# A change to a kernel

A Trainium2 kernel in raw Bass. Each change is traced through the code before it is run; then its result is given, and at the end why.

## The inputs

The reference program's inputs, by name, type and shape:

~~~text
x: float32 [2, 2048, 512]
ctx_1024: float32 [2, 77, 512]
mask_BxSxS2_ik1: int32 [2, 2048, 77]
L0_xattn_gamma: float32 [512]
L0_xattn_beta: float32 [512]
L0_ffn_qw: float32 [512, 512]
L0_ffn_qb: float32 [512]
L0_ffn_kw: float32 [512, 128]
L0_ffn_kb: float32 [128]
L0_ffn_vw: float32 [512, 128]
L0_ffn_vb: float32 [128]
L0_ffn_ow: float32 [512, 512]
L0_ffn_ob: float32 [512]
L0_ffn_gate_w: float32 [512, 8]
L0_ffn_w1: float32 [8, 512, 1024]
L0_ffn_w2: float32 [8, 1024, 512]
L0_ffn_norm1_w: float32 [512]
L0_ffn_norm2_w: float32 [512]
~~~

## The kernel

This version passes the check below. Parts that the changes do not touch are left out, as marked.

~~~python
from contextlib import ExitStack
import concourse.bass as bass
from concourse import mybir
F32 = mybir.dt.float32
F32R = mybir.dt.float32r
I32 = mybir.dt.int32
U32 = mybir.dt.uint32
ALU = mybir.AluOpType
ACT = mybir.ActivationFunctionType
AXX = mybir.AxisListType.X
P = 128
B, S, D = 2, 2048, 512
N = B * S
CT = 77
DK = D // P
H, KV, HD = 16, 4, 32
G = H // KV
CH = 512
TT = CH // P
NC = N // CH
# ... lines 21 to 28 stand in the diff
class Scope:
    taken = set()
# ... lines 31 to 37 left out
    def sb(self, name, shape, dt=F32):
        return self.stack.enter_context(self.nc.sbuf_tensor(f"{self.tag}_{name}", shape, dt))
    def ps(self, name, shape, dt=F32):
        return self.stack.enter_context(self.nc.psum_tensor(f"{self.tag}_{name}", shape, dt))
    def sem(self, name):
        handle = self.stack.enter_context(self.nc.semaphore(f"{self.tag}_{name}"))
        assert handle.num not in self.taken, "too many semaphores"
        self.taken.add(handle.num)
        return handle
# ... lines 47 to 59 left out
def over_rows(ap, rows=P):
    return ap.rearrange("(a n) -> a n", a=1).broadcast_to((rows, ap.shape[0]))
def phase_project(nc, x, ctx, mask, gamma, beta, qw, qb, kw, kb, vw, vb, ob, x1_d, y_d, qh_d, ql_d, kh_d, kl_d, v_d):
# ... lines 63 to 65 left out
    with Scope(nc, "p1") as s:
# ... lines 67 to 86 left out
        x1 = s.sb("x1", [P, TT, D])
# ... lines 88 to 98 left out
        rstd = s.sb("rstd", [P, 3, TT])
        half = s.sb("half", [P, TT])
# ... lines 101 to 127 left out
        x1_st, y_st, qa_st, qb_st, k_st, v_st = (s.sem(n) for n in ("x1_st", "y_st", "qa_st", "qb_st", "k_st", "v_st"))
        gate_sem = s.sem("gate")
        block = s.block()
        def gate(eng):
            eng.sem_inc(gate_sem, 1)
        @block.sync
        def _(sp):
            def load(c):
                sp.dma_start(X[:], x[bass.ds(c, 1)].rearrange("a (t p) d -> p (a t) d", p=P)).then_inc(x_in, 16)
                sp.dma_start(MK[:], mask[bass.ds(c, 1)].rearrange("a (t p) n -> p (a t) n", p=P)).then_inc(mask_in, 16)
            def hold(sem, n):
                sp.wait_ge(sem, n)
                gate(sp)
# ... lines 141 to 230 left out
        def _(act):
# ... lines 232 to 250 left out
            def exps(c, first=False):
# ... lines 252 to 255 left out
                for t in range(TT):
                    nc.scalar.activation(pr[:, t, :], lg[:, t, :], ACT.Exp, bias=nmx[:, t:t + 1],
                                         accum_out=psum_e[:, t:t + 1]).then_inc(pr_made, 1)
# ... lines 259 to 442 left out
        def _(pe):
# ... lines 444 to 517 left out
            with pe.Fori(2, NC) as i:
                chunk(i)
            transposes(NC - 1, y, y_made, y_tr, yl_made)
# ... lines 521 to 527 stand in the diff
    ORDER = [[BASE[kt] + EXTRA[g].get(kt, "") for kt in range(KT)] for g in range(KV)]
# ... lines 529 to 542 left out
    ROUTES, PLACED = 2 * TT + 3, 18
    ZR = 4
    NZ = E * CAP // (P * ZR)
# ... lines 546 to 550 left out
    MULTI = [n for n, tiles in enumerate(GROUPS) if len(tiles) > 1]
    GROUP_OF = {t: n for n, tiles in enumerate(GROUPS) for t in tiles}
    assert len(MULTI) % 2 == 0 and sum("".join(BASE).count(x) for x in "D") == NS
    def added(tile):
# ... lines 555 to 561 left out
    def slots(first, last):
# ... lines 563 to 590 left out
    with Scope(nc, "p2") as s:
        ident = s.sb("ident", [P, P])
        ones = s.sb("ones", [P, P])
        before = s.sb("before", [P, P])
        ow_hi = s.sb("ow_hi", [P, KV, D], F32R)
        ow_lo = s.sb("ow_lo", [P, KV, D], F32R)
        norm_row = s.sb("norm_row", [P, D])
        gw = s.sb("gw", [P, DK, 32])
        fold = s.sb("fold", [P, E])
        iota_e = s.sb("iota_e", [P, E])
        ecap = s.sb("ecap", [P, E])
        KS = s.sb("KS", [98, KV, S], F32R)
        QS = s.sb("QS", [98, KV, G, CH], F32R)
        VS = s.sb("VS", [P, KV, KT, HD])
        PR = s.sb("PR", [P, 6, G, CH])
        PP = s.sb("PP", [P, 2, G, CH])
        mxp = s.sb("mxp", [P, TT * G, S // CH])
        mxv = s.sb("mxv", [P, TT, G])
        mhl = s.sb("mhl", [P, TT, 2, G], F32R)
        mrow = s.sb("mrow", [2 * G, CH], F32R)
# ... lines 611 to 626 stand in the diff
        oh = s.sb("oh", [P, 2, TT, E])
        sel = s.sb("sel", [P, TT, E])
        sigm = s.sb("sigm", [P, TT, 2])
        wsum = s.sb("wsum", [P, TT])
        prefix = s.sb("prefix", [P, TT, E])
        base = s.sb("base", [P, TT + 1, E])
        room = s.sb("room", [P, TT, E])
# ... lines 634 to 641 stand in the diff
        ps_pv = s.ps("ps_pv", [P, CH])
        ps_den = s.ps("ps_den", [P, CH])
        (const_in, ident_made, const_made, owh_made, owl_made, zero_made, zero_st) = (
            s.sem(n) for n in ("const_in", "ident_made", "const_made", "owh_made", "owl_made", "zero_made", "zero_st"))
# ... lines 646 to 648 left out
        a_mm, a_read, mxv_made, mh_made, ml_made = (s.sem(n) for n in ("a_mm", "a_read", "mxv_made", "mh_made", "ml_made"))
        sc_mm, ex_made, add_made, pv_mm, den_mm = (s.sem(n) for n in ("sc_mm", "ex_made", "add_made", "pv_mm", "den_mm"))
# ... lines 651 to 657 stand in the diff
            eng.sem_inc(gate_sem, 1)
        def unit(c, g):
            return KV * c + g
        def per_expert(ap):
            return ap.rearrange("p (a e) -> p a e", a=1).broadcast_to((P, TT, E))
        @block.sync
        def _(sp):
            def hold(sem, n):
                sp.wait_ge(sem, n)
                gate(sp)
            def load(c, g):
                row = c // CB * CB
                heads = slice(G * HD * g, G * HD * (g + 1))
                for part, src in ((0, qh_d), (1, qh_d), (2, ql_d)):
                    sp.dma_start(f32(QS[32 * part:32 * part + 32, g, :, :]),
                                 src[bass.ds(c, 1), heads, :].rearrange("a (j d) q -> d (a j) q", d=HD)).then_inc(q_in[g], 16)
                for part, src in ((0, kh_d), (1, kl_d), (2, kh_d)):
                    sp.dma_start(f32(KS[32 * part:32 * part + 32, g, :]).rearrange("d (n q) -> d n q", n=CB),
                                 src[bass.ds(row, CB), HD * g:HD * (g + 1), :].rearrange("n d q -> d n q")).then_inc(q_in[g], 16)
                sp.dma_start(VS[:, g, :, :].rearrange("p (n t) d -> p n t d", n=CB),
# ... lines 678 to 701 stand in the diff
                    if g == 0 and not first:
                        load_y(c - 1)
                    if first:
                        with sp.Fori(NZ // KV * g, NZ // KV * (g + 1)) as i:
# ... lines 706 to 713 stand in the diff
                        hold(sc_mm, NSC * (unit(c, g) + 1))
                        hold(pv_mm, KT * (unit(c, g) + 1))
                        load(nxt, g)
            load(0, 0)
            ow_raw = PR[:, 0, :, :]
            sp.dma_start(ow_raw, ow.rearrange("(g p) n -> p g n", p=P)).then_inc(const_in, 16)
            sp.dma_start(norm_row[:], over_rows(norm1)).then_inc(const_in, 16)
            sp.wait_ge(dve_const, 1)
            sp.dma_start(gw[:, :, 0:E], gate_w.rearrange("(k p) e -> p k e", p=P)).then_inc(const_in, 16)
            for g in range(1, KV):
                load(0, g)
# ... lines 725 to 742 stand in the diff
            nc.gpsimd.memset(ones[:], 1.0).then_inc(const_made, 1)
            nc.gpsimd.memset(half[:], -0.5).then_inc(const_made, 1)
            nc.gpsimd.memset(base[:, TT, :], 0.0).then_inc(const_made, 1)
            for e in range(E):
                nc.gpsimd.memset(iota_e[:, e:e + 1], float(e)).then_inc(const_made, 1)
                nc.gpsimd.memset(ecap[:, e:e + 1], float(e * CAP)).then_inc(const_made, 1)
# ... lines 749 to 758 stand in the diff
                buf = MULTI.index(group) % 2
                if k == 1:
                    m = MULTI.index(group)
                    if m >= 2:
                        pool.wait_ge(den_mm, NS * u + MULTI[m - 2] + 1)
                    elif not first:
                        pool.wait_ge(den_mm, NS * (u - 1) + MULTI[m - 2] + 1)
                    pool.wait_ge(ex_made, NSC * u + G * (tile + 1))
                    nc.gpsimd.tensor_tensor(PP[:, buf, :, :], PR[:, tile_at(u, tile - 1), :, :], PR[:, tile_at(u, tile), :, :], ALU.add).then_inc(add_made, 1)
                else:
                    pool.wait_ge(ex_made, NSC * u + G * (tile + 1))
                    pool.wait_ge(add_made, len(ADDS) * u + n)
                    nc.gpsimd.tensor_tensor(PP[:, buf, :, :], PP[:, buf, :, :], PR[:, tile_at(u, tile), :, :], ALU.add).then_inc(add_made, 1)
# ... lines 772 to 777 left out
            def step(c, k):
                pool.wait_ge(placed, PLACED * c + k)
# ... lines 780 to 785 left out
            def rank(c, read):
# ... lines 787 to 796 left out
                nc.gpsimd.tensor_scalar(room[:], prefix[:], float(CAP), None, ALU.is_lt).then_inc(placed, 1)
                step(c, 9)
                nc.gpsimd.tensor_tensor(prefix[:], prefix[:], per_expert(ecap[:]), ALU.add).then_inc(placed, 1)
                step(c, 10)
                for m, of in enumerate((prefix, room)):
                    nc.gpsimd.tensor_tensor(prod[:, m, :, :, :], oh[:], of[:].rearrange("p (a t) e -> p a t e", a=1).broadcast_to((P, 2, TT, E)), ALU.mult).then_inc(placed, 1)
            def finish(c):
                pool.wait_ge(summed, c + 1)
# ... lines 805 to 820 stand in the diff
            def send(c, ns):
                pool.wait_ge(placed, PLACED * (c + 1))
                gate(pool)
# ... lines 824 to 830 stand in the diff
                    for n in range(len(ADDS)):
                        add(unit(c, g), n, first and g == 0)
# ... lines 833 to 857 left out
        def _(act):
# ... lines 859 to 884 left out
            def squares(c, t, projected):
# ... lines 886 to 892 stand in the diff
                act.wait_ge(exp_made, 2 * c + 1)
# ... lines 894 to 926 left out
        def _(dve):
# ... lines 928 to 930 left out
            def maximum(u, a, at):
                count, bank = at
# ... lines 933 to 943 left out
            def maxima_split(u, at, first=False):
                count, bank = at
# ... lines 946 to 954 left out
            def attend(u):
                dve.wait_ge(inverted, TT * u + TT)
                dve.wait_ge(pvs_made, u + 1)
                nc.vector.tensor_tensor(ps_den[:], pvs[:], ps_den[:], ALU.mult).then_inc(att_made, 1)
# ... lines 959 to 962 left out
            def project_out(c, t, at):
                count, bank = at
# ... lines 965 to 974 stand in the diff
                dve.wait_ge(a_mm, count + 1)
                nc.vector.tensor_copy(srT[:, t, :, :], ps_a[:, bank, :].rearrange("p (k n) -> p k n", k=DK)).then_inc(a_read, 1)
# ... lines 977 to 983 stand in the diff
                if c > 0:
                    dve.wait_ge(placed, PLACED * c)
                nc.vector.tensor_scalar(lgt[:], ps_a[:, bank, 0:TT * E].rearrange("p (t e) -> p t e", t=TT), 17.5, None, ALU.min).then_inc(a_read, 1)
            def top_two(c, read):
                dve.wait_ge(a_read, read)
                gate(dve)
                for t in range(TT):
                    nc.vector.max(top[:, t, :], lgt[:, t, :]).then_inc(route, 1)
            def top_indices(c):
                dve.wait_ge(route, ROUTES * c + TT)
                gate(dve)
                for t in range(TT):
# ... lines 996 to 1005 stand in the diff
            def invert_sigmoids(c):
                dve.wait_ge(exp_made, 2 * c + 2)
                nc.vector.reciprocal(sigm[:], sigm[:]).then_inc(inv_made, 1)
            def invert_sums(c):
                dve.wait_ge(placed, PLACED * c + 2)
                nc.vector.reciprocal(wsum[:], wsum[:]).then_inc(inv_made, 1)
            def ranks_out(c, at):
                count, bank = at
                dve.wait_ge(a_mm, count + 1)
                nc.vector.tensor_copy(rk[:], ps_a[:, bank, 0:2 * TT * E].rearrange("p (m t e) -> p m t e", m=2, t=TT)).then_inc(a_read, 1)
# ... lines 1016 to 1075 left out
            maxima_split(0, (NA + EARLY, (NA + EARLY) % AK), first=True)
            for g in range(KV):
# ... lines 1078 to 1083 stand in the diff
            for c in range(1, NC - 1):
                body(c)
            body(NC - 1, last=True)
            for part in range(TT):
# ... lines 1088 to 1107 left out
        def _(pe):
            def take(at):
                count, bank = at
# ... lines 1111 to 1113 left out
            def score_maxima(g, a, at):
                t, j, kb = a // (G * CB), a // CB % G, a % CB
                bank = take(at)
                nc.tensor.matmul(ps_a[:, bank, :], QS[0:96, g, j, t * P:(t + 1) * P], KS[0:96, g, kb * CH:(kb + 1) * CH],
                                 start=True, stop=True).then_inc(a_mm, 1)
            def maxima_transposed(u, at):
                bank = take(at)
# ... lines 1121 to 1136 left out
            def denominators(u, n):
                tiles = GROUPS[n]
                if len(tiles) > 1:
                    pe.wait_ge(add_made, len(ADDS) * u + added(tiles[-1]))
                    src = PP[:, MULTI.index(n) % 2, :, :]
                else:
                    pe.wait_ge(ex_made, NSC * u + G * (tiles[0] + 1))
                    src = PR[:, tile_at(u, tiles[0]), :, :]
# ... lines 1145 to 1148 left out
            def project_out(c, t, at):
                bank = take(at)
# ... lines 1151 to 1157 left out
            def rows_transposed(c, t, at):
                bank = take(at)
# ... lines 1160 to 1163 left out
            def logits(c, at, rows_read):
                bank = take(at)
                pe.wait_ge(a_read, rows_read)
                for k in range(DK):
                    last = nc.tensor.matmul(ps_a[32 * k:32 * (k + 1), bank, :], gw[:, k, :], srT[:, :, k, :], start=True, stop=True)
                last.then_inc(a_mm, 1)
            def logits_summed(c, at, quarters_read):
# ... lines 1171 to 1177 stand in the diff
                pe.wait_ge(sel_made, c + 1)
                nc.tensor.matmul(ps_a[:, bank, 0:TT * E], before[:], sel[:].rearrange("p t e -> p (t e)"), start=True, stop=True)
                nc.tensor.matmul(ps_a[:, bank, TT * E:2 * TT * E], ones[:], sel[:].rearrange("p t e -> p (t e)"), start=True, stop=True).then_inc(a_mm, 1)
# ... lines 1181 to 1241 left out
            pe.wait_ge(q_in[1], 96)
            for a in range(EARLY):
                score_maxima(1, a, (NA + a, (NA + a) % AK))
            pe.wait_ge(ident_made, 2)
            maxima_transposed(0, (NA + EARLY, (NA + EARLY) % AK))
            pe.wait_ge(const_made, 4 + 2 * E)
            pe.wait_ge(dve_const, 2)
            pe.wait_ge(fold_made, DK - 1)
            pe.wait_ge(owl_made, KV)
            body(0, first=True)
            for c in range(1, NC - 1):
# ... lines 1253 to 1260 left out
            for t in range(TT):
                rows_transposed(NC - 1, t, (TAIL + TT + t, (TAIL + TT + t) % AK))
# ... lines 1263 to 1288 stand in the diff
        hh = s.sb("hh", [P, 2, FK, WB * P], F32R)
        hl = s.sb("hl", [P, 2, FK, WB * P], F32R)
        YE = s.sb("YE", [P, 2, D])
        ps_t = s.ps("ps_t", [P, 2, CH])
        ps_h = s.ps("ps_h", [P, HB + 1, CH])
        ps_y = s.ps("ps_y", [P, 2, CH])
        ident_made = s.sem("ident_made")
        w1_in, w2_in, w1h_made, w1l_made, w2h_made, w2l_made = (s.sem(n) for n in ("w1_in", "w2_in", "w1h_made", "w1l_made", "w2h_made", "w2l_made"))
# ... lines 1297 to 1303 stand in the diff
        def hold(eng, sem, n):
# ... lines 1305 to 1311 stand in the diff
        def _(sp):
            def load_block(e, b):
# ... lines 1314 to 1325 stand in the diff
                        hold(sp, w1l_made, DK * (e + 1))
                        load_w1(e + 1)
                    if not last and b == 1:
                        hold(sp, w2l_made, FK * (e + 1))
                        load_w2(e + 1)
            load_w1(0)
# ... lines 1332 to 1360 stand in the diff
                act.wait_ge(w1_in, 16 * e + 16)
                if not (isinstance(e, int) and e == 0):
                    act.wait_ge(h_mm, FK * NB * e)
                for k in range(DK):
                    nc.scalar.activation(w1h[:, k, :], w1_raw[:, k, :], ACT.Copy).then_inc(w1h_made, 1)
            def split_w2(e, ks):
                if 0 in ks:
                    act.wait_ge(w2_in, 16 * e + 16)
# ... lines 1369 to 1411 left out
        def _(dve):
            def split_w1(e):
                for k in range(DK):
                    dve.wait_ge(w1h_made, DK * e + k + 1)
                    nc.vector.tensor_tensor(w1l[:, k, :], w1_raw[:, k, :], f32(w1h[:, k, :]), ALU.subtract).then_inc(w1l_made, 1)
            def split_w2(e, ks):
# ... lines 1418 to 1426 stand in the diff
            def hidden_low(e, b, with_w2=False, last=False):
                n = TILES[b] * P
                m = NB * e + b
                for f in range(FK):
                    dve.wait_ge(hh_made, FK * m + f + 1)
                    nc.vector.tensor_tensor(hl[:, b % 2, f, 0:n], hf[:, f % 2, 0:n], f32(hh[:, b % 2, f, 0:n]), ALU.subtract).then_inc(hl_made, 1)
                    if f in BETWEEN and not last:
# ... lines 1434 to 1460 stand in the diff
        @block.tensor
        def _(pe):
            def transposes(e, b, ks, first=False):
                m = NB * e + b
                if 0 in ks:
                    pe.wait_ge(xe_in[b % 2], 16 * (NB // 2 * e + b // 2) + 16)
                for k in ks:
# ... lines 1468 to 1502 left out
            def body(e, first=False, last=False):
                for b in range(NB):
# ... lines 1505 to 1507 left out
                    elif not first:
                        down(e - 1, NB - 1)
# ... lines 1510 to 1512 left out
            with pe.Fori(1, E - 1) as e:
                body(e)
            body(E - 1, last=True)
            down(E - 1, NB - 1)
# ... lines 1517 to 1591 stand in the diff
            for i in range(2):
# ... lines 1593 to 1645 stand in the diff
def kernel(**inputs):
# ... lines 1647 to 1658 left out
~~~

## The check

Each version is built for the chip and then run in the instruction-level simulator with its race detector on. The run must end, and the outputs must be finite and agree with the reference within bounds. A version can fail by a data race, a semaphore race, a deadlock, NaN or inf, wrong values, a read of memory that it has not written, or a refusal by the build. The simulator fills memory that was never written with NaN and refuses most reads of bytes that still belong to an earlier tile.

## Change 1, to the kernel above

~~~diff
--- before.py
+++ after.py
@@ -21,8 +21,9 @@
 CB = S // CH
 KT = S // P
 E, F = 8, 1024
+TOKEN, EXPERTS, WEIGHTS, DX = D, D + 1, D + 3, D + 16
 CAP = int(1.25 * N * 2 / E)
-KEEP = 1
+PRE = 4
 NEG = -9e15
 LN_EPS = 1e-5
 RMS_EPS = 1e-6
@@ -521,7 +522,7 @@
             for n in range(NM):
                 project(NC - 1, n)
             values_transposed(NC - 1)
-def phase_attend(nc, y_d, qh_d, ql_d, kh_d, kl_d, v_d, ow, norm1, gate_w, src_d, xe_d, slot_d, wt_d):
+def phase_attend(nc, y_d, qh_d, ql_d, kh_d, kl_d, v_d, ow, norm1, gate_w, src_d, xe_d):
     BASE = ["VABBABAB", "AVABAABBAB", "AVABABBAB", "VABBBAABA", "DABBABAAB", "ABBAVVBAB", "BAABBABV", "VAABABBAB",
             "VABAABBAB", "VVAABABBAB", "VAABBABABAV", "DABABBAAB", "ADABBAABB", "ABADABABAB", "ABBABABAVVVM", "BABBAABAD"]
     EXTRA = {0: {11: "O", 13: "O", 15: "O"}, 1: {1: "O", 10: "R", 11: "R", 12: "R", 13: "R"}, 2: {0: "L", 1: "N", 8: "K"}, 3: {}}
@@ -611,16 +612,14 @@
         pvs = s.sb("pvs", [P, CH])
         at_hi = s.sb("at_hi", [P, KV, CH], F32R)
         at_lo = s.sb("at_lo", [P, KV, CH], F32R)
-        SR = s.sb("SR", [P, 2, TT, D])
+        SR = s.sb("SR", [P, 2, TT, DX])
         srT = s.sb("srT", [P, TT, DK, P])
         sq = s.sb("sq", [P, D])
         ss = s.sb("ss", [P, TT])
         sv = s.sb("sv", [P, TT])
         sr_rstd = s.sb("sr_rstd", [P, TT])
         half = s.sb("half", [P, TT])
-        lgq = s.sb("lgq", [P, CH])
         lgt = s.sb("lgt", [P, TT, E])
-        topf = s.sb("topf", [P, TT, 2])
         top = s.sb("top", [P, TT, 8])
         topi = s.sb("topi", [P, TT, 8], U32)
         rk = s.sb("rk", [P, 2, TT, E])
@@ -634,8 +633,10 @@
         prod = s.sb("prod", [P, 2, 2, TT, E])
         chosen = s.sb("chosen", [P, 2, 2, TT])
         far = s.sb("far", [P, 2, TT])
-        place = s.sb("place", [P, 2, 2, TT])
-        places = s.sb("places", [P, 2, 2, TT], I32)
+        place = s.sb("place", [P, 2, TT])
+        places = s.sb("places", [P, 2, TT], I32)
+        number = s.sb("number", [P, 2, TT], I32)
+        token = s.sb("token", [P, TT])
         wt = s.sb("wt", [P, 2, TT])
         ps_a = s.ps("ps_a", [P, AK, CH])
         ps_b = s.ps("ps_b", [P, BK, CH])
@@ -651,7 +652,7 @@
         pvs_made, att_made, ath_made, atl_made = (s.sem(n) for n in ("pvs_made", "att_made", "ath_made", "atl_made"))
         y_in, ss_made, sv_made, rstd_made, sr_made = (s.sem(n) for n in ("y_in", "ss_made", "sv_made", "rstd_made", "sr_made"))
         fold_made, route, sel_made, exp_made, inv_made, placed, summed = (s.sem(n) for n in ("fold_made", "route", "sel_made", "exp_made", "inv_made", "placed", "summed"))
-        src_st, slot_st, wt_st, sent, gate_sem = (s.sem(n) for n in ("src_st", "slot_st", "wt_st", "sent", "gate"))
+        src_st, sent, numbered, gate_sem = (s.sem(n) for n in ("src_st", "sent", "numbered", "gate"))
         dve_const, inverted = s.sem("dve_const"), s.sem("inverted")
         block = s.block()
         def gate(eng):
@@ -678,24 +679,20 @@
                              v_d[bass.ds(row, CB), :, HD * g:HD * (g + 1)].rearrange("n (t p) d -> p n t d", p=P)).then_inc(v_in[g], 16)
             def load_y(c):
                 if c == 0:
-                    sp.wait_ge(zero_st, 16 * NZ)
+                    sp.wait_ge(zero_st, 16 * (NZ + 1))
                 elif c >= 2:
                     sp.wait_ge(sent, 16 * 2 * TT * (c - 1))
                     gate(sp)
                     sp.wait_ge(src_st, 16 * (c - 1))
                 gate(sp)
-                sp.dma_start(SR[:, c % 2], y_d[bass.ds(c, 1)].rearrange("a (t p) d -> p (a t) d", p=P)).then_inc(y_in, 16)
+                sp.dma_start(SR[:, c % 2, :, 0:D], y_d[bass.ds(c, 1)].rearrange("a (t p) d -> p (a t) d", p=P)).then_inc(y_in, 16)
             def maxima_to(g, read):
                 hold(a_read, read)
                 sp.dma_start(f32(QS[96:97, g, :, :]), f32(mrow[0:G, :])).then_inc(m_in, 16)
                 sp.dma_start(f32(QS[97:98, g, :, :]), f32(mrow[G:2 * G, :])).then_inc(m_in, 16)
             def store_src(c):
                 hold(sr_made, TT * c + TT)
-                sp.dma_start(src_d[bass.ds(c, 1)].rearrange("a (t p) d -> p (a t) d", p=P), SR[:, c % 2]).then_inc(src_st, 16)
-            def store_slots(c):
-                hold(placed, PLACED * (c + 1))
-                sp.dma_start(slot_d[bass.ds(c, 1)].rearrange("a p n -> p (a n)"), places[:, 1, :, :].rearrange("p k t -> p (k t)")).then_inc(slot_st, 16)
-                sp.dma_start(wt_d[bass.ds(c, 1)].rearrange("a p n -> p (a n)"), wt[:].rearrange("p k t -> p (k t)")).then_inc(wt_st, 16)
+                sp.dma_start(src_d[c].rearrange("(t p) d -> p t d", p=P), SR[:, c % 2, :, 0:D]).then_inc(src_st, 16)
             def body(c, first=False, last=False):
                 nxt = None if last else (c + 1)
                 for g in range(KV):
@@ -706,8 +703,6 @@
                             sp.dma_start(xe_rows[bass.ds(i, 1)].rearrange("a p n -> p (a n)"), zeros).then_inc(zero_st, 16)
                     if g == 2 and not first:
                         store_src(c - 1)
-                    if g == 3 and not first:
-                        store_slots(c - 1)
                     if not (last and g == KV - 1):
                         maxima_to((g + 1) % KV, m_slot(c, g) + 1)
                     if not last:
@@ -725,18 +720,18 @@
             zeros = SR[:, 0].rearrange("p t d -> p (t d)")
             xe_rows = xe_d.rearrange("(n p r) d -> n p (r d)", p=P, r=ZR)
             maxima_to(0, START)
-            hold(zero_made, 1)
+            hold(zero_made, 3)
+            sp.dma_start(src_d[NC].rearrange("(t p) d -> p t d", p=P), SR[:, 0, :, 0:D]).then_inc(zero_st, 16)
             body(0, first=True)
             for i in range(1, NC - 1):
                 body(i)
             body(NC - 1, last=True)
             load_y(NC - 1)
             store_src(NC - 1)
-            store_slots(NC - 1)
-            for sem in (src_st, slot_st, wt_st, y_in):
+            for sem in (src_st, y_in):
                 sp.wait_ge(sem, 16 * NC)
             sp.wait_ge(sent, 16 * 2 * TT * NC)
-            sp.wait_ge(zero_st, 16 * NZ)
+            sp.wait_ge(zero_st, 16 * (NZ + 1))
         @block.gpsimd
         def _(pool):
             make_identity(nc, pool, ident, ident_made)
@@ -749,10 +744,16 @@
             pool.wait_ge(const_made, 3 + 2 * E)
             nc.gpsimd.affine_select(out=before[:], in_=ones[:], compare_op=ALU.is_gt, fill=0.0, base=0,
                                     pattern=[[1, P]], channel_multiplier=-1).then_inc(const_made, 1)
+            nc.gpsimd.iota(number[:, 0, :], [[P, TT]], base=0, channel_multiplier=1).then_inc(numbered, 1)
+            nc.gpsimd.iota(number[:, 1, :], [[1, ZR]], base=N, channel_multiplier=ZR).then_inc(numbered, 1)
+            pool.wait_ge(numbered, 2)
+            nc.gpsimd.tensor_copy(token[:], number[:, 0, :]).then_inc(numbered, 1)
             nc.gpsimd.tensor_tensor(fold[:], ident[:, 0:E], ident[:, 32:32 + E], ALU.add).then_inc(fold_made, 1)
             for k in range(2, DK):
                 pool.wait_ge(fold_made, k - 1)
                 nc.gpsimd.tensor_tensor(fold[:], fold[:], ident[:, 32 * k:32 * k + E], ALU.add).then_inc(fold_made, 1)
+            pool.wait_ge(zero_made, 2)
+            nc.gpsimd.tensor_copy(SR[:, 0, :, TOKEN], number[:, 1, :]).then_inc(zero_made, 1)
             pool.wait_ge(const_in, 48)
             def add(u, n, first):
                 tile, group, k = ADDS[n]
@@ -805,16 +806,15 @@
                 pool.wait_ge(inv_made, 2 * c + 2)
                 if c > 0:
                     pool.wait_ge(sent, 16 * 2 * TT * c)
-                    pool.wait_ge(slot_st, 16 * c)
-                    pool.wait_ge(wt_st, 16 * c)
                 slot, ok = chosen[:, 0, :, :], chosen[:, 1, :, :]
-                nc.gpsimd.tensor_tensor(place[:, 1, :, :], slot, ok, ALU.mult).then_inc(placed, 1)
                 nc.gpsimd.tensor_tensor(wt[:], sigm[:].rearrange("p t k -> p k t"), ok, ALU.mult).then_inc(placed, 1)
                 nc.gpsimd.tensor_scalar(far[:], ok, -2.0 * E * CAP, 2.0 * E * CAP, ALU.mult, ALU.add).then_inc(placed, 1)
+                nc.gpsimd.tensor_scalar(SR[:, c % 2, :, TOKEN], token[:], float(CH * c), None, ALU.add).then_inc(placed, 1)
+                step(c, 13)
+                nc.gpsimd.tensor_tensor(SR[:, c % 2, :, WEIGHTS:WEIGHTS + 2].rearrange("p t k -> p k t"), wt[:],
+                                        wsum[:].rearrange("p (a t) -> p a t", a=1).broadcast_to((P, 2, TT)), ALU.mult).then_inc(placed, 1)
                 step(c, 14)
-                nc.gpsimd.tensor_tensor(wt[:], wt[:], wsum[:].rearrange("p (a t) -> p a t", a=1).broadcast_to((P, 2, TT)), ALU.mult).then_inc(placed, 1)
-                step(c, 15)
-                nc.gpsimd.tensor_tensor(place[:, 0, :, :], slot, far[:], ALU.add).then_inc(placed, 1)
+                nc.gpsimd.tensor_tensor(place[:], slot, far[:], ALU.add).then_inc(placed, 1)
                 step(c, 17)
                 gate(pool)
                 nc.gpsimd.tensor_copy(places[:], place[:]).then_inc(placed, 1)
@@ -824,7 +824,7 @@
                 for n in ns:
                     k, t = n // TT, n % TT
                     nc.gpsimd.indirect_dma_start(
-                        out=xe_d, out_offset=bass.IndirectOffsetOnAxis(ap=places[:, 0, k, t:t + 1].bitcast(U32), axis=0),
+                        out=xe_d, out_offset=bass.IndirectOffsetOnAxis(ap=places[:, k, t:t + 1].bitcast(U32), axis=0),
                         in_=SR[:, c % 2, t, :], in_offset=None, bounds_check=E * CAP - 1, oob_is_err=False).then_inc(sent, 16)
             def body(c, first=False):
                 for g in range(KV):
@@ -886,7 +886,7 @@
                 act.wait_ge(a_read, projected)
                 if t > 0:
                     act.wait_ge(ss_made, TT * c + t)
-                nc.scalar.activation(sq[:], SR[:, c % 2, t, :], ACT.Square, accum_out=ss[:, t:t + 1]).then_inc(ss_made, 1)
+                nc.scalar.activation(sq[:], SR[:, c % 2, t, 0:D], ACT.Square, accum_out=ss[:, t:t + 1]).then_inc(ss_made, 1)
             def sigmoid_exp(c):
                 act.wait_ge(route, ROUTES * c + TT)
                 nc.scalar.activation(sigm[:], top[:, :, 0:2], ACT.Exp, scale=-1.0).then_inc(exp_made, 1)
@@ -965,10 +965,10 @@
                 dve.wait_ge(a_mm, count + 1)
                 if t == 0:
                     dve.wait_ge(y_in, 16 * c + 16)
-                nc.vector.tensor_tensor(SR[:, c % 2, t, :], ps_a[:, bank, :], SR[:, c % 2, t, :], ALU.add).then_inc(a_read, 1)
+                nc.vector.tensor_tensor(SR[:, c % 2, t, 0:D], ps_a[:, bank, :], SR[:, c % 2, t, 0:D], ALU.add).then_inc(a_read, 1)
             def scale(c, t):
                 dve.wait_ge(rstd_made, c + 1)
-                nc.vector.scalar_tensor_tensor(SR[:, c % 2, t, :], SR[:, c % 2, t, :], sr_rstd[:, t:t + 1], norm_row[:],
+                nc.vector.scalar_tensor_tensor(SR[:, c % 2, t, 0:D], SR[:, c % 2, t, 0:D], sr_rstd[:, t:t + 1], norm_row[:],
                                                ALU.mult, ALU.mult).then_inc(sr_made, 1)
             def rows_out(c, t, at):
                 count, bank = at
@@ -977,7 +977,7 @@
             def quarters_out(c, at):
                 count, bank = at
                 dve.wait_ge(a_mm, count + 1)
-                nc.vector.tensor_copy(lgq[:], ps_a[:, bank, :]).then_inc(a_read, 1)
+                nc.vector.tensor_copy(sq[:], ps_a[:, bank, :]).then_inc(a_read, 1)
             def logits_out(c, at):
                 count, bank = at
                 dve.wait_ge(a_mm, count + 1)
@@ -996,10 +996,11 @@
                     nc.vector.max_index(topi[:, t, :], top[:, t, :], lgt[:, t, :]).then_inc(route, 1)
             def one_hot(c):
                 dve.wait_ge(route, ROUTES * c + 2 * TT)
-                nc.vector.tensor_copy(topf[:], topi[:, :, 0:2]).then_inc(route, 1)
+                experts = SR[:, c % 2, :, EXPERTS:EXPERTS + 2]
+                nc.vector.tensor_copy(experts, topi[:, :, 0:2]).then_inc(route, 1)
                 dve.wait_ge(route, ROUTES * c + 2 * TT + 1)
                 for k in range(2):
-                    nc.vector.tensor_tensor(oh[:, k, :, :], topf[:, :, k:k + 1].broadcast_to((P, TT, E)), per_expert(iota_e[:]), ALU.is_equal).then_inc(route, 1)
+                    nc.vector.tensor_tensor(oh[:, k, :, :], experts[:, :, k:k + 1].broadcast_to((P, TT, E)), per_expert(iota_e[:]), ALU.is_equal).then_inc(route, 1)
             def select(c):
                 dve.wait_ge(route, ROUTES * (c + 1))
                 nc.vector.tensor_tensor(sel[:], oh[:, 0, :, :], oh[:, 1, :, :], ALU.add).then_inc(sel_made, 1)
@@ -1078,6 +1079,8 @@
                 dve.wait_ge(owh_made, g + 1)
                 nc.vector.tensor_tensor(ow_lo[:, g, :], ow_raw[:, g, :], f32(ow_hi[:, g, :]), ALU.subtract).then_inc(owl_made, 1)
             nc.vector.memset(SR[:, 0], 0.0).then_inc(zero_made, 1)
+            dve.wait_ge(zero_made, 1)
+            nc.vector.memset(SR[:, 0, :, EXPERTS:EXPERTS + 2], -1.0).then_inc(zero_made, 1)
             dve.wait_ge(dve_const, 2)
             dve.wait_ge(const_made, 4 + 2 * E)
             body(0, first=True)
@@ -1171,7 +1174,7 @@
                 bank = take(at)
                 pe.wait_ge(a_read, quarters_read)
                 for t in range(TT):
-                    last = nc.tensor.matmul(ps_a[:, bank, t * E:(t + 1) * E], lgq[:, t * P:(t + 1) * P], fold[:], start=True, stop=True)
+                    last = nc.tensor.matmul(ps_a[:, bank, t * E:(t + 1) * E], sq[:, t * P:(t + 1) * P], fold[:], start=True, stop=True)
                 last.then_inc(a_mm, 1)
             def ranks(c, at):
                 bank = take(at)
@@ -1263,26 +1266,29 @@
             logits(NC - 1, (TAIL + 2 * TT, (TAIL + 2 * TT) % AK), TAIL + 2 * TT)
             logits_summed(NC - 1, (TAIL + 2 * TT + 1, (TAIL + 2 * TT + 1) % AK), TAIL + 2 * TT + 1)
             ranks(NC - 1, (TAIL + 2 * TT + 2, (TAIL + 2 * TT + 2) % AK))
-def phase_experts(nc, xe_d, w1, w2, ye_d, kept, src_d, x1_d, slot_d, wt_d, norm2):
+def phase_experts(nc, xe_d, w1, w2, kept, src_rows, x1_d, norm2):
     TILES = [3, 3, 2, 2]
     NB = len(TILES)
     WB = max(TILES)
     FK = F // P
     BETWEEN = {3: (0, 1), 5: (2, 3)}
     W2_SPLIT = {0: (0, 1), 1: (2, 3), 2: (4, 5), 4: (6, 7)}
-    HB = 3
+    HB, META = 3, 4
     FIRST = [sum(TILES[:b]) for b in range(NB)]
     NT = sum(TILES)
     assert NT * P == CAP and NB % 2 == 0
     with Scope(nc, "p3") as s:
         ident = s.sb("ident", [P, P])
-        w1_raw = s.sb("w1_raw", [P, DK, F])
-        w2_raw = s.sb("w2_raw", [P, FK, D])
+        w1_raw = kept.x1[:, 0:2].rearrange("p c t d -> p (c t d)").rearrange("p (k f) -> p k f", k=DK)
+        w2_raw = kept.x1[:, 2:4].rearrange("p c t d -> p (c t) d")
         w1h = s.sb("w1h", [P, DK, F], F32R)
         w1l = s.sb("w1l", [P, DK, F], F32R)
         w2h = s.sb("w2h", [P, FK, D], F32R)
         w2l = s.sb("w2l", [P, FK, D], F32R)
-        XE = s.sb("XE", [P, 2, WB, D])
+        XE = s.sb("XE", [P, 2, WB, DX])
+        token = s.sb("token", [P, NB, WB], I32)
+        share = s.sb("share", [P, NB, 2, WB])
+        weight = s.sb("weight", [P, NB, WB])
         xTh = s.sb("xTh", [P, 2, DK, WB * P], F32R)
         xTl = s.sb("xTl", [P, 2, DK, WB * P], F32R)
         hf = s.sb("hf", [P, 2, WB * P])
@@ -1297,7 +1303,7 @@
         xe_in = [s.sem("xe_in0"), s.sem("xe_in1")]
         x_tr, xh_made, xl_made, h_mm, hf_made, hh_made, hl_made, y_mm, y_out = (
             s.sem(n) for n in ("x_tr", "xh_made", "xl_made", "h_mm", "hf_made", "hh_made", "hl_made", "y_mm", "y_out"))
-        y_st = [s.sem("y_st0"), s.sem("y_st1")]
+        meta_made, y_added = s.sem("meta_made"), s.sem("y_added")
         kept_in = s.sem("kept_in")
         gate_sem = s.sem("gate")
         block = s.block()
@@ -1305,7 +1311,6 @@
             eng.wait_ge(sem, n)
             eng.sem_inc(gate_sem, 1)
         xe_v = xe_d.rearrange("(e t p) d -> e p t d", p=P, t=NT)
-        ye_v = ye_d.rearrange("(e t p) d -> e p t d", p=P, t=NT)
         w1_v = w1.rearrange("e (k p) f -> e p k f", p=P)
         w2_v = w2.rearrange("e (k p) d -> e p k d", p=P)
         @block.sync
@@ -1314,12 +1319,13 @@
                 sp.dma_start(XE[:, b % 2, 0:TILES[b], :],
                              xe_v[bass.ds(e, 1), :, FIRST[b]:FIRST[b] + TILES[b], :].rearrange("a p t d -> p (a t) d")).then_inc(xe_in[b % 2], 16)
             def load_w1(e):
-                sp.dma_start(w1_raw[:], w1_v[bass.ds(e, 1)].rearrange("a p k f -> p (a k) f")).then_inc(w1_in, 16)
+                sp.dma_start(w1_raw, w1_v[bass.ds(e, 1)].rearrange("a p k f -> p (a k) f")).then_inc(w1_in, 16)
             def load_w2(e):
-                sp.dma_start(w2_raw[:], w2_v[bass.ds(e, 1)].rearrange("a p k f -> p (a k) f")).then_inc(w2_in, 16)
+                sp.dma_start(w2_raw, w2_v[bass.ds(e, 1)].rearrange("a p k f -> p (a k) f")).then_inc(w2_in, 16)
             def body(e, last=False):
                 for b in range(NB):
                     if b < NB - 2 or not last:
+                        sp.wait_ge(meta_made, META * (NB * e + b + 1))
                         hold(sp, x_tr, DK * (NB * e + b + 1))
                         load_block(e + (b + 2) // NB, (b + 2) % NB)
                     if not last and b == 0:
@@ -1332,29 +1338,31 @@
             load_block(0, 0)
             load_block(0, 1)
             load_w2(0)
-            with sp.Fori(0, E - 1) as e:
+            for e in range(E - 1):
                 body(e)
-            sp.dma_start(kept.slots[:].rearrange("p c k t -> p c (k t)"), slot_d.rearrange("c p n -> p c n")).then_inc(kept_in, 16)
-            sp.dma_start(kept.wts[:].rearrange("p c k t -> p c (k t)"), wt_d.rearrange("c p n -> p c n")).then_inc(kept_in, 16)
             sp.dma_start(kept.norm_row[:], over_rows(norm2)).then_inc(kept_in, 16)
             body(E - 1, last=True)
-            for c in range(KEEP):
-                sp.dma_start(kept.src[:, c, :, :], src_d[c].rearrange("(t p) d -> p t d", p=P)).then_inc(kept_in, 16)
+            hold(sp, w1l_made, DK * E)
+            hold(sp, w2l_made, FK * E)
+            for c in range(PRE):
                 sp.dma_start(kept.x1[:, c, :, :], x1_d[c].rearrange("(t p) d -> p t d", p=P)).then_inc(kept_in, 16)
-            sp.wait_ge(kept_in, 16 * (3 + 2 * KEEP))
+            sp.wait_ge(kept_in, 16 * (1 + PRE))
         @block.gpsimd
         def _(pool):
             make_identity(nc, pool, ident, ident_made)
-            def store(e, b, t):
-                n = FIRST[b] + t
-                hold(pool, y_out, NT * e + n + 1)
-                pool.dma_start(ye_v[bass.ds(e, 1), :, n:n + 1, :].rearrange("a p t d -> p (a t d)"), YE[:, n % 2, :]).then_inc(y_st[n % 2], 16)
-            with pool.Fori(0, E) as e:
+            def add_rows(e, b, t):
+                n = NT * e + FIRST[b] + t
+                pool.wait_ge(meta_made, META * (NB * e + b + 1))
+                if n > 0:
+                    pool.wait_ge(y_added, 16 * n)
+                hold(pool, y_out, n + 1)
+                nc.gpsimd.indirect_dma_start(out=src_rows, out_offset=bass.IndirectOffsetOnAxis(ap=token[:, b, t:t + 1].bitcast(U32), axis=0),
+                                             in_=YE[:, n % 2, :], in_offset=None, compute_op=ALU.add).then_inc(y_added, 16)
+            for e in range(E):
                 for b in range(NB):
                     for t in range(TILES[b]):
-                        store(e, b, t)
-            for i in range(2):
-                pool.wait_ge(y_st[i], 16 * E * NT // 2)
+                        add_rows(e, b, t)
+            pool.wait_ge(y_added, 16 * E * NT)
         @block.scalar
         def _(act):
             def split_w1(e):
@@ -1418,9 +1426,24 @@
                 for k in ks:
                     dve.wait_ge(w2h_made, FK * e + k + 1)
                     nc.vector.tensor_tensor(w2l[:, k, :], w2_raw[:, k, :], f32(w2h[:, k, :]), ALU.subtract).then_inc(w2l_made, 1)
+            def meta(e, b):
+                n = TILES[b]
+                m = NB * e + b
+                rows = XE[:, b % 2, 0:n, :]
+                dve.wait_ge(xe_in[b % 2], 16 * (NB // 2 * e + b // 2) + 16)
+                if m >= NB:
+                    dve.wait_ge(y_added, 16 * (NT * (e - 1) + FIRST[b] + TILES[b]))
+                nc.vector.tensor_copy(token[:, b, 0:n], rows[:, :, TOKEN]).then_inc(meta_made, 1)
+                for k in range(2):
+                    nc.vector.scalar_tensor_tensor(share[:, b, k, 0:n], rows[:, :, EXPERTS + k], float(e), rows[:, :, WEIGHTS + k],
+                                                   ALU.is_equal, ALU.mult).then_inc(meta_made, 1)
+                dve.wait_ge(meta_made, META * m + 3)
+                nc.vector.tensor_tensor(weight[:, b, 0:n], share[:, b, 0, 0:n], share[:, b, 1, 0:n], ALU.add).then_inc(meta_made, 1)
             def rows_low(e, b, ks):
                 n = TILES[b] * P
                 m = NB * e + b
+                if 0 in ks:
+                    meta(e, b)
                 for k in ks:
                     dve.wait_ge(xh_made, DK * m + k + 1)
                     nc.vector.tensor_tensor(xTl[:, b % 2, k, 0:n], ps_t[:, k % 2, 0:n], f32(xTh[:, b % 2, k, 0:n]), ALU.subtract).then_inc(xl_made, 1)
@@ -1434,27 +1457,28 @@
                         rows_low(e + (b + 1) // NB, (b + 1) % NB, BETWEEN[f])
                     if with_w2 and f in W2_SPLIT:
                         split_w2(e, W2_SPLIT[f])
-            def rows_out(e, b, first=False):
+            def rows_out(e, b):
                 for t in range(TILES[b]):
                     n = FIRST[b] + t
                     dve.wait_ge(y_mm, NT * e + n + 1)
-                    if not first or n >= 2:
-                        dve.wait_ge(y_st[n % 2], 16 * (NT // 2 * e + n // 2))
-                    nc.vector.tensor_copy(YE[:, n % 2, :], ps_y[:, n % 2, :]).then_inc(y_out, 1)
+                    if NT * e + n >= 2:
+                        dve.wait_ge(y_added, 16 * (NT * e + n - 1))
+                    dve.wait_ge(meta_made, META * (NB * e + b + 1))
+                    nc.vector.tensor_scalar(YE[:, n % 2, :], ps_y[:, n % 2, :], weight[:, b, t:t + 1], None, ALU.mult).then_inc(y_out, 1)
             def body(e, first=False, last=False):
                 for b in range(NB):
                     hidden_low(e, b, b == 1 and not first, last and b == NB - 1)
                     if b == NB - 1 and not last:
                         split_w1(e + 1)
                     if b > 0:
-                        rows_out(e, b - 1, first and b == 1)
+                        rows_out(e, b - 1)
                     elif not first:
                         rows_out(e - 1, NB - 1)
             split_w1(0)
             rows_low(0, 0, range(DK))
             split_w2(0, range(FK))
             body(0, first=True)
-            with dve.Fori(1, E - 1) as e:
+            for e in range(1, E - 1):
                 body(e)
             body(E - 1, last=True)
             rows_out(E - 1, NB - 1)
@@ -1517,75 +1541,55 @@
 class Kept:
     def __init__(self, s):
         self.norm_row = s.sb("norm_row", [P, D])
-        self.slots = s.sb("slots", [P, NC, 2, TT], I32)
-        self.wts = s.sb("wts", [P, NC, 2, TT])
-        self.src = s.sb("src", [P, KEEP, TT, D])
-        self.x1 = s.sb("x1", [P, KEEP, TT, D])
-def phase_combine(nc, kept, ye_d, src_d, x1_d, out):
-    YB = 3
-    norm_row, slots, wts = kept.norm_row, kept.slots, kept.wts
+        self.x1 = s.sb("x1", [P, PRE, TT, D])
+def phase_combine(nc, kept, src_d, x1_d, out):
+    norm_row = kept.norm_row
     with Scope(nc, "p4") as s:
         half = s.sb("half", [P, TT])
-        SR = s.sb("SR", [P, 2, TT, D])
-        X1 = s.sb("X1", [P, 2, TT, D])
-        YG = s.sb("YG", [P, YB, TT, 2, D])
+        SR = s.sb("SR", [P, NC, TT, D])
+        X1 = s.sb("X1", [P, NC - PRE, TT, D])
         OUT = s.sb("OUT", [P, 2, TT, D])
         sq = s.sb("sq", [P, D])
-        ss = s.sb("ss", [P, 2, TT])
-        sv = s.sb("sv", [P, 2, TT])
-        rstd = s.sb("rstd", [P, 2, TT])
+        ss = s.sb("ss", [P, NC, TT])
+        sv = s.sb("sv", [P, NC, TT])
+        rstd = s.sb("rstd", [P, NC, TT])
         half_made = s.sem("half_made")
-        sr_in = [s.sem("sr_in0"), s.sem("sr_in1")]
-        x1_in = [s.sem("x1_in0"), s.sem("x1_in1")]
-        yg_in = [s.sem(f"yg_in{i}") for i in range(YB)]
+        sr_in = [s.sem(f"sr_in{c}") for c in range(NC)]
+        x1_in = [s.sem(f"x1_in{c}") for c in range(NC - PRE)]
         out_st = [s.sem("out_st0"), s.sem("out_st1")]
-        add0, add1, ss_made, sv_made, rs_made, n_made, o_made = (s.sem(n) for n in ("add0", "add1", "ss_made", "sv_made", "rs_made", "n_made", "o_made"))
+        ss_made, sv_made, rs_made, n_made, o_made = (s.sem(n) for n in ("ss_made", "sv_made", "rs_made", "n_made", "o_made"))
         block = s.block()
-        def src_rows(c):
-            return kept.src[:, c] if c < KEEP else SR[:, (c - KEEP) % 2]
         def x1_rows(c):
-            return kept.x1[:, c] if c < KEEP else X1[:, (c - KEEP) % 2]
+            return kept.x1[:, c] if c < PRE else X1[:, c - PRE]
         @block.sync
         def _(sp):
-            for c in range(KEEP, NC):
-                i = (c - KEEP) % 2
-                if c >= KEEP + 2:
-                    sp.wait_ge(o_made, TT * (c - 1))
-                sp.dma_start(SR[:, i, :, :], src_d[c].rearrange("(t p) d -> p t d", p=P)).then_inc(sr_in[i], 16)
-                sp.dma_start(X1[:, i, :, :], x1_d[c].rearrange("(t p) d -> p t d", p=P)).then_inc(x1_in[i], 16)
+            def load(c):
+                sp.dma_start(SR[:, c, :, :], src_d[c].rearrange("(t p) d -> p t d", p=P)).then_inc(sr_in[c], 16)
+            for c in range(PRE):
+                load(c)
+            for c in range(PRE, NC):
+                load(c)
+                sp.dma_start(X1[:, c - PRE, :, :], x1_d[c].rearrange("(t p) d -> p t d", p=P)).then_inc(x1_in[c - PRE], 16)
         @block.gpsimd
         def _(pool):
             nc.gpsimd.memset(half[:], -0.5).then_inc(half_made, 1)
             pool.wait_ge(half_made, 1)
-            def fetch(c):
-                if c >= YB:
-                    pool.wait_ge(add1, TT * (c - YB + 1))
-                for t in range(TT):
-                    for k in range(2):
-                        nc.gpsimd.indirect_dma_start(out=YG[:, c % YB, t, k, :], out_offset=None, in_=ye_d,
-                                                     in_offset=bass.IndirectOffsetOnAxis(ap=slots[:, c, k, t:t + 1].bitcast(U32), axis=0)).then_inc(yg_in[c % YB], 16)
-            for c in range(YB - 1):
-                fetch(c)
             for c in range(NC):
-                i = c % 2
-                if c + YB - 1 < NC:
-                    fetch(c + YB - 1)
                 pool.wait_ge(ss_made, TT * c + TT)
-                nc.gpsimd.tensor_scalar(sv[:, i, :], ss[:, i, :], 1.0 / D, RMS_EPS, ALU.mult, ALU.add).then_inc(sv_made, 1)
+                nc.gpsimd.tensor_scalar(sv[:, c, :], ss[:, c, :], 1.0 / D, RMS_EPS, ALU.mult, ALU.add).then_inc(sv_made, 1)
                 pool.wait_ge(sv_made, c + 1)
-                nc.gpsimd.tensor_tensor(rstd[:, i, :], sv[:, i, :], half[:], ALU.pow).then_inc(rs_made, 1)
+                nc.gpsimd.tensor_tensor(rstd[:, c, :], sv[:, c, :], half[:], ALU.pow).then_inc(rs_made, 1)
         @block.scalar
         def _(act):
             def store(c):
-                i = c % 2
                 act.wait_ge(o_made, TT * c + TT)
-                act.dma_start(out[c].rearrange("(t p) d -> p t d", p=P), OUT[:, i, :, :]).then_inc(out_st[i], 16)
+                act.dma_start(out[c].rearrange("(t p) d -> p t d", p=P), OUT[:, c % 2, :, :]).then_inc(out_st[c % 2], 16)
             for c in range(NC):
-                for t in range(TT):
-                    act.wait_ge(add1, TT * c + t + 1)
+                act.wait_ge(sr_in[c], 16)
+                for t in range(TT):
                     if c + t > 0:
                         act.wait_ge(ss_made, TT * c + t)
-                    nc.scalar.activation(sq[:], src_rows(c)[:, t, :], ACT.Square, accum_out=ss[:, c % 2, t:t + 1]).then_inc(ss_made, 1)
+                    nc.scalar.activation(sq[:], SR[:, c, t, :], ACT.Square, accum_out=ss[:, c, t:t + 1]).then_inc(ss_made, 1)
                 if c > 0:
                     store(c - 1)
             store(NC - 1)
@@ -1593,53 +1597,39 @@
                 act.wait_ge(out_st[i], 16 * NC // 2)
         @block.vector
         def _(dve):
-            def add(c):
-                rows = src_rows(c)
-                if c >= KEEP:
-                    dve.wait_ge(sr_in[(c - KEEP) % 2], 16 * ((c - KEEP) // 2 + 1))
-                dve.wait_ge(yg_in[c % YB], 16 * 2 * TT * (c // YB + 1))
-                for k, added in ((0, add0), (1, add1)):
-                    for t in range(TT):
-                        if k == 1:
-                            dve.wait_ge(add0, TT * c + t + 1)
-                        nc.vector.scalar_tensor_tensor(rows[:, t, :], YG[:, c % YB, t, k, :], wts[:, c, k, t:t + 1], rows[:, t, :],
-                                                       ALU.mult, ALU.add).then_inc(added, 1)
-            def finish(c):
+            for c in range(NC):
                 i = c % 2
+                dve.wait_ge(sr_in[c], 16)
                 dve.wait_ge(rs_made, c + 1)
-                if c >= KEEP:
-                    dve.wait_ge(x1_in[(c - KEEP) % 2], 16 * ((c - KEEP) // 2 + 1))
                 if c >= 2:
                     dve.wait_ge(out_st[i], 16 * (c // 2))
                 for t in range(TT):
-                    nc.vector.scalar_tensor_tensor(OUT[:, i, t, :], src_rows(c)[:, t, :], rstd[:, i, t:t + 1], norm_row[:],
+                    nc.vector.scalar_tensor_tensor(OUT[:, i, t, :], SR[:, c, t, :], rstd[:, c, t:t + 1], norm_row[:],
                                                    ALU.mult, ALU.mult).then_inc(n_made, 1)
+                if c >= PRE:
+                    dve.wait_ge(x1_in[c - PRE], 16)
                 for t in range(TT):
                     dve.wait_ge(n_made, TT * c + t + 1)
                     nc.vector.tensor_tensor(OUT[:, i, t, :], OUT[:, i, t, :], x1_rows(c)[:, t, :], ALU.add).then_inc(o_made, 1)
-            add(0)
-            for c in range(NC):
-                if c + 1 < NC:
-                    add(c + 1)
-                finish(c)
 def build_layer(nc, x, ctx_1024, mask, gamma, beta, qw, qb, kw, kb, vw, vb, ow, ob, gate_w, w1, w2, norm1, norm2, out):
     Scope.taken.clear()
     def scratch(name, shape, dt=F32):
         return nc.dram_tensor(name, shape, dt, kind="Internal").ap()
-    x1_d, y_d, src_d = (scratch(n, (NC, CH, D)) for n in ("x1_d", "y_d", "src_d"))
+    x1_d, y_d = (scratch(n, (NC, CH, D)) for n in ("x1_d", "y_d"))
+    src_rows = scratch("src_d", (N + CH, D))
+    src_d = src_rows.rearrange("(n q) d -> n q d", q=CH)
     qh_d, ql_d = scratch("qh_d", (NC, D, CH)), scratch("ql_d", (NC, D, CH))
     kh_d, kl_d, v_d = scratch("kh_d", (NC, P, CH)), scratch("kl_d", (NC, P, CH)), scratch("v_d", (NC, CH, P))
-    xe_d, ye_d = scratch("xe_d", (E * CAP, D)), scratch("ye_d", (E * CAP, D))
-    slot_d, wt_d = scratch("slot_d", (NC, P, 2 * TT), I32), scratch("wt_d", (NC, P, 2 * TT))
+    xe_d = scratch("xe_d", (E * CAP, DX))
     def chunks(ap):
         return ap.rearrange("b (n q) d -> (b n) q d", q=CH)
     phase_project(nc, chunks(x), ctx_1024, chunks(mask), gamma, beta, qw, qb, kw, kb, vw, vb, ob,
                   x1_d, y_d, qh_d, ql_d, kh_d, kl_d, v_d)
-    phase_attend(nc, y_d, qh_d, ql_d, kh_d, kl_d, v_d, ow, norm1, gate_w, src_d, xe_d, slot_d, wt_d)
+    phase_attend(nc, y_d, qh_d, ql_d, kh_d, kl_d, v_d, ow, norm1, gate_w, src_d, xe_d)
     with Scope(nc, "kept") as s:
         kept = Kept(s)
-        phase_experts(nc, xe_d, w1, w2, ye_d, kept, src_d, x1_d, slot_d, wt_d, norm2)
-        phase_combine(nc, kept, ye_d, src_d, x1_d, chunks(out))
+        phase_experts(nc, xe_d, w1, w2, kept, src_rows, x1_d, norm2)
+        phase_combine(nc, kept, src_d, x1_d, chunks(out))
 INPUTS = ["x", "ctx_1024", "mask_BxSxS2_ik1", "L0_xattn_gamma", "L0_xattn_beta", "L0_ffn_qw", "L0_ffn_qb", "L0_ffn_kw",
           "L0_ffn_kb", "L0_ffn_vw", "L0_ffn_vb", "L0_ffn_ow", "L0_ffn_ob", "L0_ffn_gate_w", "L0_ffn_w1", "L0_ffn_w2",
           "L0_ffn_norm1_w", "L0_ffn_norm2_w"]
~~~

### Trace

1. Hunks in order.
- Constants: TOKEN=512, EXPERTS=513, WEIGHTS=515, DX=528, PRE=4.
- phase_attend: slot_d and wt_d dropped; SR becomes [P,2,TT,528]; lgq and topf removed; place/places shrink to [P,2,TT]; new number (I32), token, semaphore numbered.
- Sync: zero_st target 16*(NZ+1); y load and src store use columns 0:D; store_slots removed; hold(zero_made,3); new zero store to src_d[NC].
- Pool: two iotas, copy to token, copy to SR[:,0,:,TOKEN]; finish rewritten; send indexes places[:,k,t] and still sends in_=SR[:, c%2, t, :].
- Act/DVE: 0:D slices; quarters_out writes sq; one_hot writes experts into SR; second memset of -1; PE logits_summed reads sq.
- phase_experts: w1_raw/w2_raw alias kept.x1; XE width 528; meta(); accumulate scatter add_rows; y_added, meta_made; loops unrolled.
- Kept and phase_combine: whole SR [P,NC,TT,D], no gathers.
- build_layer: src_rows (N+CH, D), xe_d width DX.

2. Who writes each column of SR? Width is 528 in both buffers.
- Buffer 0: `nc.vector.memset(SR[:, 0], 0.0)` covers all 4×528 columns.
- Buffer 1, per odd chunk: load_y writes `SR[:, c % 2, :, 0:D]` (0..511); finish writes TOKEN (512) and `WEIGHTS:WEIGHTS + 2` (515, 516); one_hot writes `EXPERTS:EXPERTS + 2` (513, 514).
- Columns 517..527 of buffer 1 have no writer among the printed lines. The only memset of SR names index 0.
In the old code SR had width 512 and load_y filled `SR[:, c % 2]` whole, so an initialising line for buffer 1 had no reason to exist, and the diff adds none.

3. Who reads those columns? send(c): `in_=SR[:, c % 2, t, :]`, all 528 columns.
- c=0: buffer 0, columns 517..527 are the memset zeros. Clean.
- c=1: buffer 1, tiles t=0..3, k=0,1: eight indirect DMAs, each reading 11 columns × 128 partitions never written in this scope.
The p2 scope is allocated after p1 is released, so those bytes either were never written or still belong to a p1 tile. The second case is refused outright by the simulator. In the first case the read is of unwritten memory; the NaN would travel into xe_d columns 517..527 and into XE, where meta reads only columns 512..516. Whether the transposes in phase 3 stay within 0:D is in left-out lines. This read happens on every schedule at chunk 1.

4. The placed counter. PLACED=18. Before finish, step(c,10) is followed by two prod products, count 12. Old finish: place1 13, wt 14, far 15, wt 16, place0 17, copy 18. New finish: wt 13, far 14, token 15, weights 16, place 17, copy 18. Six increments in both, the total still 18.
- `step(c, 13)` precedes the read of wt. Increments come from Pool completions in program order, so 13 is wt. Closed.
- `step(c, 14)` precedes the read of far; `step(c, 17)` precedes the copy to places; send waits for 18, which covers TOKEN and WEIGHTS writes.

5. Reuse of SR's metadata columns. finish(c) waits `sent >= 16*8*c`, so all sends of chunk c-1 and earlier are complete before the token write. one_hot(c) writes buffer c%2, last read by send(c-2); load_y(c) waits `sent >= 128*(c-1)`, and DVE waits y_in for chunk c in project_out at t=0 before one_hot. The chain orders it. For c=0, load_y waits zero_st 16*(NZ+1): NZ = 8*1280/512 = 20, so 336, matching 20 zero stores plus the src_d[8] store.

6. The zero image. zero_made: memset (1), memset of -1 after `wait_ge(zero_made, 1)` (2), Pool copy after `wait_ge(zero_made, 2)` (3). Sync holds at 3. Each threshold has a single chain of increments. Shapes: zeros is 4×528 = 2112 per partition, xe_rows is (r d) = 4×528. Dummy tokens are N + 4p + r = 4096..4607, inside src_rows of 4608 rows. Within one add_rows DMA of 128 consecutive xe rows, unused rows give 4p+r values from at most 128 consecutive positions modulo 512, so they are unique; real tokens are unique per expert. The Trainium skill, "DMA: Bandwidth & Descriptors", requires unique scatter indices within one DMA, and this is met.

7. numbered and token. `wait_ge(numbered, 2)` precedes both reads of number. The copy to token raises numbered to 3, and no printed line waits for 3. token is first read in finish(0) on Pool. Between them Pool waits on fold_made and later placed, raised by later Pool instructions. Both copy and read are same-partition. Pool's later completion waits give a chain through in-order completion, so a race here is unlikely though not excluded.

8. sq shared between squares and quarters_out. Act writes sq in squares(c,t); DVE overwrites it in quarters_out; PE reads it in logits_summed. squares(c) → ss_made → rstd → scale → rows_transposed → logits → quarters_out: the rstd link is in left-out lines, but it is the data path. Next chunk: squares(c+1) waits a_read for its projection, a DVE instruction after logits_out(c), which waited a_mm for logits_summed(c). That orders the PE read before the Act write, provided logits_out(c) precedes project_out(c+1) in the left-out DVE schedule.

9. Phase 3 counts. meta raises meta_made 1+2+1 = 4 = META. Block m: wait 4m+3 before weight; rows_out and add_rows wait 4(m+1). XE reload waits meta_made and x_tr. add_rows n waits `y_added >= 16*n`, so accumulates are serialised, as the accumulate rule demands. YE reuse: n=2 waits 16, add 0 done. meta(e,b) waits for adds through block (e-1,b): for e=1,b=0, 16*3, issued in hidden_low(0,3), after rows_out(0,0) ran in body b=1. No cycle. For e=1,b=3: adds through 10, rows_out(0,3) ran in body(1) b=0, before hidden_low(1,2). Closed.

10. Aliasing kept.x1: w1_raw is 2×4×512 = 4096 = 4×1024; w2_raw is 8×512. The x1 loads wait w1l_made 32 and w2l_made 64; each low split follows its high split, so the raw reads are over.

11. Space per partition, phase 3: kept 34 KiB, four weight tiles 64, XE 12.4, xT 24, hf 3, hh/hl 48, YE 4, ident 0.5: about 190 KiB, fits in about 208. Phase 4: 34+64+32+16+2 = 148 KiB. Phase 2 gains 512 B in SR and loses 2 KiB of lgq. Semaphores in phase 4 grow by a few; the total under the `taken` assertion cannot be formed from printed lines.

12. Weighing. The certain fault is step 3: send(1) reads columns 517..527 of SR buffer 1, which no printed line writes, on every schedule, in phase 2 and before any phase 3 code. The token wait (step 7) and the sq sharing (step 8) are only possible races. A build refusal is not indicated by any printed operand. The forecast is a read of unwritten or foreign memory at the first send of chunk 1; a pass would need the simulator to let the DMA carry those unused bytes through.

Verdict before the run: it reads memory that it has not written, or goes out of bounds (chance of passing: 17 in 100).

### Result

The version read memory that it had not written, or went out of bounds.

~~~text
RuntimeError: Attempt to read data for sbuf tensor p2_SR (id: 68) accessed memory that's partially uninitialized
~~~

## Trying a fix

Step 3 found this fault: the partially uninitialized p2_SR of the message is buffer 1, whose columns 517..527 `send(1)` reads. One repair is to write them before that send. The existing memset suits, since SP, Pool and DVE already order themselves behind `zero_made`.

~~~diff
--- before.py
+++ after.py
@@ -1079,5 +1079,5 @@
                 dve.wait_ge(owh_made, g + 1)
                 nc.vector.tensor_tensor(ow_lo[:, g, :], ow_raw[:, g, :], f32(ow_hi[:, g, :]), ALU.subtract).then_inc(owl_made, 1)
-            nc.vector.memset(SR[:, 0], 0.0).then_inc(zero_made, 1)
+            nc.vector.memset(SR[:], 0.0).then_inc(zero_made, 1)
             dve.wait_ge(zero_made, 1)
             nc.vector.memset(SR[:, 0, :, EXPERTS:EXPERTS + 2], -1.0).then_inc(zero_made, 1)
~~~

The memset now covers both buffers, and Pool waits for `zero_made` at 2 before any send, so `send(1)` finds all 528 columns written. SP holds at 3 before it loads rows into buffer 1, so the zeros cannot land on them. No count or space total changes. What remains is a fault in the rewritten later phases that this one hid, such as the read of `token` without its own wait; the counts traced there close, so a pass is likely. Chance of passing: 77 in 100.

The patched version passed the check.

The pass confirms that the read of unwritten bytes is gone; the patched version was not run on a chip. The message names `p2_SR` but neither a buffer nor an instruction. The patch adds writes to buffer 1 alone, so its pass puts the unwritten bytes there, and the only printed line that reads columns 517..527 of that buffer is the `in_` of `send`, first for chunk 1. The patch cures the fault. It adds one order that is not needed: the zero stores now also wait for the zeros of buffer 1, which they never read. A separate DVE memset of `SR[:, 1, :, WEIGHTS + 2:DX]` should also serve if a wait orders `send(1)` after it; that was not run. The try counts the read of `token` without its own wait among the later phases, which is wrong: that read stands in `finish` of `phase_attend`, and `add_rows` waits for `meta_made` before it uses the tile of the same name in `phase_experts`.

## Why change 1 failed

The rule comes from the message: an SBUF read such as this DMA's is refused if part of it was never written. Before the change the same `in_=SR[:, c % 2, t, :]` was safe because SR was 512 wide and `load_y` filled the whole buffer that it loaded.

On a chip (not run) the DMA would copy stale bytes into padding of `xe_d` and `XE`. `meta` reads only 512 to 516, and the transposes, partly left out, run over DK = 4 blocks, so likely only the checker objects.

The trace in hindsight. Steps 2 and 3 decided it. One phrase in step 2 is false: "The only memset of SR names index 0"; two are printed in the failing version, `SR[:, 0]` and `SR[:, 0, :, EXPERTS:EXPERTS + 2]`, both on buffer 0, so the finding stands.

The result settles the doubt of steps 3 and 12: the simulator refuses the read instead of carrying NaN onward. The patched version keeps both points that the trace left open, no printed wait for `numbered` at 3 (step 7) and the shared `sq` (step 8), and the race detector reported neither. Step 8 and the transposes in step 3 rested on left-out lines; step 4 assumed that only Pool raises `placed`.

To carry over. When a double-buffered tile is widened with extra or padding columns and any instruction still reads whole rows, list the writer of every column in each buffer separately. An initialising memset on buffer 0 does not write the columns of buffer 1 that a load of `0:D` leaves out.
